# Full two-layer graph network kernel: degree counting, three edge passes, three node passes and the batch-norm rows, in raw Bass with hand-written semaphores

A Trainium2 kernel in raw Bass, reviewed for correctness before it was run.

## The reference

~~~python
import numpy as np
import jax
import jax.numpy as jnp
def _softmax(x, axis=-1):
    return jax.nn.softmax(x, axis=axis)
def _gelu(x):
    return jax.nn.gelu(x, approximate=True)
def _silu(x):
    return jax.nn.silu(x)
def _sigmoid(x):
    return jax.nn.sigmoid(x)
def _layernorm(x, axis=-1, eps=1e-05):
    m = jnp.mean(x, axis=axis, keepdims=True)
    v = jnp.var(x, axis=axis, keepdims=True)
    return (x - m) / jnp.sqrt(v + eps)
def _scatter_add(tgt, idx, src, axis=0):
    return tgt.at[idx].add(src)
def _segment_sum(src, seg, n):
    return jax.ops.segment_sum(src, seg, n)
kernel_name = 'mk_gnn_resnorm_d2_gnn_r64_f3cad3'
def setup_inputs(seed: int=0):
    np.random.seed(seed)
    _w = jnp.asarray
    def _rec_inputs():
        import jax
        import jax.numpy as jnp
        _gk = jax.random.key(seed)
        x = -0.0003713 + 1 * jax.random.normal(jax.random.fold_in(_gk, 1), (100000, 128), jnp.float32)
        src = jax.random.randint(jax.random.fold_in(_gk, 2), (50000,), 0, 100000, jnp.int32)
        dst = jax.random.randint(jax.random.fold_in(_gk, 3), (50000,), 0, 100000, jnp.int32)
        _o = jnp.argsort(dst, stable=True)
        src = src[_o]
        dst = dst[_o]
        edge_weight = jax.random.uniform(jax.random.fold_in(_gk, 13), (50000,), jnp.float32, 0.0, 0.999999)
        return (x, src, dst, edge_weight)
    x, src, dst, edge_weight = _rec_inputs()
    def _L0_gnn_setup():
        import jax, jax.numpy as jnp
        import numpy as np
        N = 100000
        E = 25000
        D = 128
        EPS = 1e-05
        def gcn_conv(x, W, b, src, dst, w, n):
            h = x @ W
            deg = jax.ops.segment_sum(w, dst, num_segments=n)
            dinv = jnp.where(deg > 0, deg ** (-0.5), 0.0)
            norm = dinv[src] * w * dinv[dst]
            out = jax.ops.segment_sum(h[src] * norm[:, None], dst, num_segments=n)
            return out + b
        def batch_norm(x, gamma, beta):
            m = x.mean(axis=0)
            v = x.var(axis=0)
            return gamma * (x - m) * jax.lax.rsqrt(v + EPS) + beta
        key = jax.random.key(seed)
        ks = jax.random.split(key, 10)
        x = jax.random.normal(ks[0], (N, D), dtype=jnp.float32)
        edge_index = jax.random.randint(ks[1], (2, E), 0, N, dtype=jnp.int64)
        edge_weight = jax.random.uniform(ks[2], (E,), dtype=jnp.float32)
        s = 1.0 / np.sqrt(D)
        W1 = jax.random.uniform(ks[3], (D, D), jnp.float32, -s, s)
        b1 = jax.random.uniform(ks[4], (D,), jnp.float32, -s, s)
        W2 = jax.random.uniform(ks[5], (D, D), jnp.float32, -s, s)
        b2 = jax.random.uniform(ks[6], (D,), jnp.float32, -s, s)
        g1 = jnp.ones((D,), jnp.float32)
        beta1 = jnp.zeros((D,), jnp.float32)
        g2 = jnp.ones((D,), jnp.float32)
        beta2 = jnp.zeros((D,), jnp.float32)
        return {'x': x, 'edge_index': edge_index, 'edge_weight': edge_weight, 'W1': W1, 'b1': b1, 'W2': W2, 'b2': b2, 'g1': g1, 'beta1': beta1, 'g2': g2, 'beta2': beta2}
    _L0_gnn_all = _L0_gnn_setup()
    _L0_gnn_in = {k: v for k, v in _L0_gnn_all.items() if k in ('W1', 'b1', 'W2', 'b2', 'g1', 'beta1', 'g2', 'beta2')}
    del _L0_gnn_all
    def _L1_gnn_setup():
        import jax, jax.numpy as jnp
        import numpy as np
        N_VAR, N_FAC, N_EDGE, D = (100000, 50000, 15625, 128)
        key = jax.random.key(seed)
        ks = jax.random.split(key, 8)
        return {'variables': jax.random.normal(ks[0], (N_VAR, D), dtype=jnp.float32), 'factors': jax.random.normal(ks[1], (N_FAC, D), dtype=jnp.float32), 'senders': jax.random.randint(ks[2], (N_EDGE,), 0, N_VAR), 'receivers': jax.random.randint(ks[3], (N_EDGE,), 0, N_FAC), 'Wm': jax.random.normal(ks[4], (2 * D, D), dtype=jnp.float32) * (1.0 / np.sqrt(2 * D)), 'bm': jnp.zeros((D,), dtype=jnp.float32), 'Wc': jax.random.normal(ks[5], (2 * D, D), dtype=jnp.float32) * (1.0 / np.sqrt(2 * D)), 'bc': jnp.zeros((D,), dtype=jnp.float32)}
    _L1_gnn_all = _L1_gnn_setup()
    _L1_gnn_in = {k: v for k, v in _L1_gnn_all.items() if k in ('factors', 'Wm', 'bm', 'Wc', 'bc')}
    del _L1_gnn_all
    return {'x': x, 'src': src, 'dst': dst, 'edge_weight': edge_weight, 'L0_gnn_W1': _L0_gnn_in['W1'], 'L0_gnn_b1': _L0_gnn_in['b1'], 'L0_gnn_W2': _L0_gnn_in['W2'], 'L0_gnn_b2': _L0_gnn_in['b2'], 'L0_gnn_g1': _L0_gnn_in['g1'], 'L0_gnn_beta1': _L0_gnn_in['beta1'], 'L0_gnn_g2': _L0_gnn_in['g2'], 'L0_gnn_beta2': _L0_gnn_in['beta2'], 'L1_gnn_factors': _L1_gnn_in['factors'], 'L1_gnn_Wm': _L1_gnn_in['Wm'], 'L1_gnn_bm': _L1_gnn_in['bm'], 'L1_gnn_Wc': _L1_gnn_in['Wc'], 'L1_gnn_bc': _L1_gnn_in['bc']}
def reference(x, src, dst, edge_weight, L0_gnn_W1, L0_gnn_b1, L0_gnn_W2, L0_gnn_b2, L0_gnn_g1, L0_gnn_beta1, L0_gnn_g2, L0_gnn_beta2, L1_gnn_factors, L1_gnn_Wm, L1_gnn_bm, L1_gnn_Wc, L1_gnn_bc):
    import jax
    import jax.numpy as jnp
    def _L0_gnn_ref(x, edge_index, edge_weight, W1, b1, W2, b2, g1, beta1, g2, beta2):
        import jax, jax.numpy as jnp
        import numpy as np
        N = 100000
        E = 25000
        D = 128
        EPS = 1e-05
        def gcn_conv(x, W, b, src, dst, w, n):
            h = x @ W
            deg = jax.ops.segment_sum(w, dst, num_segments=n)
            dinv = jnp.where(deg > 0, deg ** (-0.5), 0.0)
            norm = dinv[src] * w * dinv[dst]
            out = jax.ops.segment_sum(h[src] * norm[:, None], dst, num_segments=n)
            return out + b
        def batch_norm(x, gamma, beta):
            m = x.mean(axis=0)
            v = x.var(axis=0)
            return gamma * (x - m) * jax.lax.rsqrt(v + EPS) + beta
        loops = jnp.arange(N, dtype=edge_index.dtype)
        src = jnp.concatenate([edge_index[0], loops])
        dst = jnp.concatenate([edge_index[1], loops])
        w = jnp.concatenate([edge_weight, jnp.ones((N,), edge_weight.dtype)])
        h = gcn_conv(x, W1, b1, src, dst, w, N)
        h = jax.nn.relu(batch_norm(h, g1, beta1))
        h = gcn_conv(h, W2, b2, src, dst, w, N)
        h = jax.nn.relu(batch_norm(h, g2, beta2))
        return h
    def _L1_gnn_ref(variables, factors, senders, receivers, Wm, bm, Wc, bc):
        import jax, jax.numpy as jnp
        import numpy as np
        N_VAR, N_FAC, N_EDGE, D = (100000, 50000, 15625, 128)
        x_i = variables[senders]
        x_j = factors[receivers]
        x = jnp.concatenate([x_i, x_j], axis=-1)
        msg = jax.nn.relu(x @ Wm + bm)
        agg = jax.ops.segment_sum(msg, senders, num_segments=variables.shape[0])
        h = jnp.concatenate([variables, agg], axis=-1)
        h = jax.nn.relu(h @ Wc + bc)
        return variables + h
    edge_index = jnp.stack([src, dst])
    x = _layernorm(x + _L0_gnn_ref(x, edge_index, edge_weight, L0_gnn_W1, L0_gnn_b1, L0_gnn_W2, L0_gnn_b2, L0_gnn_g1, L0_gnn_beta1, L0_gnn_g2, L0_gnn_beta2), axis=-1)
    x = _layernorm(x + _L1_gnn_ref(x, L1_gnn_factors, src, dst, L1_gnn_Wm, L1_gnn_bm, L1_gnn_Wc, L1_gnn_bc), axis=-1)
    return x
_drawn_inputs = setup_inputs
def setup_inputs(seed=0):
    import zlib
    import numpy as np
    out = dict(_drawn_inputs(seed))
    spreads = {'L0_gnn_g1': (1.0, 0.2),
     'L0_gnn_beta1': (0.0, 0.1),
     'L0_gnn_g2': (1.0, 0.2),
     'L0_gnn_beta2': (0.0, 0.1),
     'L1_gnn_bm': (0.0, 0.748),
     'L1_gnn_bc': (0.0, 0.1)}
    factors = {'L0_gnn_b1': 8.0, 'L0_gnn_b2': 8.0}
    for name, (base, spread) in spreads.items():
        noise = np.random.default_rng([zlib.crc32(name.encode()), seed]).standard_normal(out[name].shape)
        drawn = base * np.exp(spread * noise) if base else spread * noise
        out[name] = jnp.asarray(drawn.astype(out[name].dtype))
    for name, factor in factors.items():
        out[name] = (out[name] * factor).astype(out[name].dtype)
    return out
~~~

## The kernel

A first version; none has passed the check yet.

The kernel computes a GCN block and a factor-graph block, each with a residual and a layer norm, over 100000 nodes and 50000 edges in groups of 512. In the GCN block it aggregates before applying each weight matrix. Edges of a group that share a key are merged by an equality matmul, so that each accumulating scatter names a row once and duplicates go to spare rows. Engines run double-buffered static and `Fori` trips, ordered by counting semaphores and by a per-group `Chain` on the Vector engine.

~~~python
from contextlib import ExitStack
import concourse.bass as bass
from concourse import mybir
F32 = mybir.dt.float32
BF16 = mybir.dt.bfloat16
I32 = mybir.dt.int32
ALU = mybir.AluOpType
ACT = mybir.ActivationFunctionType
N = 100000
E = 50000
FACTORS = 50000
D = 128
SLOTS = 4
GROUP = 128 * SLOTS
EPS = 1e-5
NODE_FULL, NODE_TAIL = N // GROUP, (N % GROUP) // SLOTS
EDGE_FULL, EDGE_TAIL = E // GROUP, (E % GROUP) // SLOTS
NODE_GROUPS, EDGE_GROUPS = NODE_FULL + 1, EDGE_FULL + 1
DEG_COLS = NODE_GROUPS * SLOTS
ACC_ROWS = N + GROUP
ZERO_COLS = ACC_ROWS * D // 128 // 48
DMA = 16
def wait(eng, sem, value):
    if not isinstance(value, int) or value > 0:
        eng.wait_ge(sem, value)
def sweep(eng, full, tail, step):
    step(0, 0, 0, 128)
    step(1, 0, 1, 128)
    with eng.Fori(1, full // 2) as turn:
        step(2 * turn, turn, 0, 128)
        step(2 * turn + 1, turn, 1, 128)
    if full % 2:
        step(full - 1, full // 2, 0, 128)
    step(full, full // 2, full % 2, tail)
def wait_apart(eng, C, *waits):
    waits = [(sem, v) for sem, v in waits if not isinstance(v, int) or v > 0]
    for sem, value in waits:
        eng.wait_ge(sem, value)
    if waits:
        eng.sem_inc(C["passed"], 1)
class Chain:
    def __init__(self, eng, sem):
        self.eng, self.sem, self.base, self.n, self.per = eng, sem, 0, 0, None
    def start(self, group):
        self.base, self.n = group * (self.per or 0), 0
    def link(self, ins, apart=None):
        ins.then_inc(self.sem, 1)
        self.n += 1
        if apart is None:
            self.eng.wait_ge(self.sem, self.base + self.n)
        else:
            wait_apart(self.eng, apart, (self.sem, self.base + self.n))
    def end(self):
        self.per = self.per or self.n
        assert self.n == self.per, (self.n, self.per)
def row_groups(x, group, partitions, cols):
    rows = x[bass.ds(group * GROUP, partitions * SLOTS), :]
    return rows.rearrange("(p s) c -> p s c", s=SLOTS)
def item_groups(x, group, partitions):
    return x[bass.ds(group * GROUP, partitions * SLOTS)].rearrange("(p s) -> p s", s=SLOTS)
def build(nc, x, src, dst, w, W1, b1, W2, b2, g1, beta1, g2, beta2, factors, Wm, bm, Wc, bc, out):
    top = ExitStack()
    with top:
        C = {}
        def keep(name, shape, dt=F32):
            C[name] = top.enter_context(nc.sbuf_tensor(name, shape, dt))
            return C[name]
        def dram(name, shape):
            return nc.dram_tensor(name, shape, F32).ap()
        scaled = dram("scaled", (N, D))
        table1 = dram("table1", (N, D + 1))
        table2 = dram("table2", (N, 2 * D))
        sums = [dram(f"sums{i}", (ACC_ROWS, D)) for i in range(3)]
        for name in ("ident", "W1", "W2", "Wm_i", "Wm_j", "Wc_x", "Wc_a"):
            keep(name, [128, 128])
        C["passed"] = top.enter_context(nc.semaphore("passed"))
        keep("one_row", [1, 128])
        keep("bm_row", [1, D])
        keep("bc_row", [1, D])
        keep("vectors", [D, 6])
        keep("earlier", [128, SLOTS, GROUP])
        keep("spare", [128, SLOTS], I32)
        keep("iota_lo", [128, 128])
        keep("iota_col", [128, DEG_COLS])
        keep("zero", [128, ZERO_COLS])
        keep("eps", [128, 1])
        keep("dinv", [128, DEG_COLS])
        keep("bn_rows1", [128, 2, D])
        keep("bn_rows2", [128, 2, D])
        keep("stats", [D, NODE_GROUPS * 6])
        setup(nc, C, W1, W2, Wm, Wc, bm, bc, (b1, g1, beta1, b2, g2, beta2))
        degrees(nc, C, dst, w, sums)
        scale_nodes(nc, C, x, scaled)
        edges(nc, C, "e1", 1, src, dst, w, scaled, sums[0], factors)
        nodes(nc, C, "n1", 1, x, scaled, sums[0], table1)
        norm_rows(nc, C, "m1", 0, C["bn_rows1"])
        edges(nc, C, "e2", 2, src, dst, w, table1, sums[1], factors)
        nodes(nc, C, "n2", 2, x, table1, sums[1], table2)
        norm_rows(nc, C, "m2", 3, C["bn_rows2"])
        edges(nc, C, "e3", 3, src, dst, w, table2, sums[2], factors)
        nodes(nc, C, "n3", 3, x, table2, sums[2], out)
def setup(nc, C, W1, W2, Wm, Wc, bm, bc, vectors):
    with ExitStack() as ctx:
        loaded = ctx.enter_context(nc.semaphore("setup_loaded"))
        filled = ctx.enter_context(nc.semaphore("setup_filled"))
        block = ctx.enter_context(nc.Block())
        @block.sync
        def _(sp):
            n = 0
            for name, part in (("W1", W1), ("W2", W2), ("Wm_i", Wm[0:D, :]), ("Wm_j", Wm[D:2 * D, :]),
                               ("Wc_x", Wc[0:D, :]), ("Wc_a", Wc[D:2 * D, :])):
                sp.dma_start(C[name][:, :], part).then_inc(loaded, DMA)
                n += 1
            for name, row in (("bm_row", bm), ("bc_row", bc)):
                sp.dma_start(C[name][:, :], row.rearrange("(o n) -> o n", o=1)).then_inc(loaded, DMA)
                n += 1
            for i, v in enumerate(vectors):
                sp.dma_start(C["vectors"][:, i:i + 1], v.rearrange("(n o) -> n o", o=1)).then_inc(loaded, DMA)
                n += 1
            sp.wait_ge(loaded, DMA * n)
        @block.gpsimd
        def _(pool):
            pool.memset(C["ident"][:, :], 0.0).then_inc(filled, 1)
            pool.memset(C["earlier"][:, :, :], 1.0).then_inc(filled, 1)
            pool.iota(C["spare"][:, :], pattern=[[1, SLOTS]], base=N, channel_multiplier=SLOTS)
            pool.iota(C["iota_lo"][:, :], pattern=[[1, 128]], base=0, channel_multiplier=0,
                      allow_small_or_imprecise_dtypes=True)
            pool.iota(C["iota_col"][:, :], pattern=[[1, DEG_COLS]], base=0, channel_multiplier=0,
                      allow_small_or_imprecise_dtypes=True)
            pool.wait_ge(filled, 2)
            pool.affine_select(out=C["ident"][:, :], in_=C["ident"][:, :], compare_op=ALU.not_equal, fill=1.0,
                               base=0, pattern=[[-1, 128]], channel_multiplier=1)
            for s in range(SLOTS):
                pool.affine_select(out=C["earlier"][:, s, :], in_=C["earlier"][:, s, :], compare_op=ALU.is_gt,
                                   fill=0.0, base=s, pattern=[[-1, GROUP]], channel_multiplier=SLOTS)
        @block.vector
        def _(dve):
            nc.vector.memset(C["one_row"][:, :], 1.0)
            nc.vector.memset(C["zero"][:, :], 0.0)
            nc.vector.memset(C["eps"][:, :], EPS)
def degrees(nc, C, dst, w, sums):
    HALF = DEG_COLS // 2
    with ExitStack() as ctx:
        sb = lambda name, shape, dt=F32: ctx.enter_context(nc.sbuf_tensor("d_" + name, shape, dt))
        sem = lambda name: ctx.enter_context(nc.semaphore("d_" + name))
        ids = [sb(f"ids{q}", [128, SLOTS], I32) for q in range(2)]
        ws = [sb(f"ws{q}", [128, SLOTS]) for q in range(2)]
        lo_i = sb("lo_i", [128, SLOTS], I32)
        hi_i = sb("hi_i", [128, SLOTS], I32)
        low2 = sb("low2", [128, SLOTS], I32)
        col_i = sb("col_i", [128, SLOTS], I32)
        lo = sb("lo", [128, SLOTS])
        col = sb("col", [128, SLOTS])
        part_b = sb("part_b", [128, SLOTS], BF16)
        parts = sb("parts", [128, 3, SLOTS])
        rest = sb("rest", [128, SLOTS])
        hot_lo = [sb(f"hot_lo{q}", [128, SLOTS, 3, 128], BF16) for q in range(2)]
        hot_col = [sb(f"hot_col{q}", [128, SLOTS, DEG_COLS], BF16) for q in range(2)]
        zero_b = sb("zero_b", [128, 512], BF16)
        positive = sb("positive", [128, DEG_COLS])
        root = sb("root", [128, DEG_COLS])
        deg = [ctx.enter_context(nc.psum_tensor(f"d_deg{i}", [128, 512], F32)) for i in range(2)]
        loaded = [sem(f"loaded{q}") for q in range(2)]
        chain_sem, hot_ready, hot_used = sem("chain"), sem("hot_ready"), sem("hot_used")
        zero_ready, zeroed, rooted, clamped = sem("zero_ready"), sem("zeroed"), sem("rooted"), sem("clamped")
        block = ctx.enter_context(nc.Block())
        @block.sync
        def _(sp):
            def step(g, turn, q, P):
                wait(sp, hot_ready, g - 1)
                sp.dma_start(ids[q][0:P, :], item_groups(dst, g, P)).then_inc(loaded[q], DMA)
                sp.dma_start(ws[q][0:P, :], item_groups(w, g, P)).then_inc(loaded[q], DMA)
            sweep(sp, EDGE_FULL, EDGE_TAIL, step)
        @block.scalar
        def _(act):
            for s in sums:
                flat = s.rearrange("r c -> (r c)").rearrange("(p k c) -> p k c", p=128, c=ZERO_COLS)
                for k in range(48):
                    act.dma_start(flat[:, k, :], C["zero"][:, :]).then_inc(zeroed, DMA)
            act.wait_ge(clamped, 1)
            nc.scalar.activation(root[:, :], C["dinv"][:, :], ACT.Sqrt).then_inc(rooted, 1)
            act.wait_ge(zeroed, DMA * 48 * 3)
        @block.vector
        def _(dve):
            ch = Chain(dve, chain_sem)
            nc.vector.memset(zero_b[:, :], 0.0).then_inc(zero_ready, 1)
            def step(g, turn, q, P):
                ch.start(g)
                wait(dve, hot_ready, g)
                dve.wait_ge(loaded[q], 2 * DMA * turn + 2 * DMA)
                nc.vector.tensor_scalar(lo_i[0:P, :], ids[q][0:P, :], 2, 127, ALU.logical_shift_right, ALU.bitwise_and)
                nc.vector.tensor_scalar(hi_i[0:P, :], ids[q][0:P, :], 9, 2, ALU.logical_shift_right, ALU.logical_shift_left)
                nc.vector.tensor_scalar(low2[0:P, :], ids[q][0:P, :], 3, None, ALU.bitwise_and)
                ch.link(nc.vector.tensor_copy(part_b[0:P, :], ws[q][0:P, :]))
                nc.vector.tensor_copy(parts[0:P, 0, :], part_b[0:P, :])
                ch.link(nc.vector.tensor_tensor(col_i[0:P, :], hi_i[0:P, :], low2[0:P, :], ALU.bitwise_or))
                nc.vector.tensor_copy(lo[0:P, :], lo_i[0:P, :])
                nc.vector.tensor_copy(col[0:P, :], col_i[0:P, :])
                ch.link(nc.vector.tensor_tensor(rest[0:P, :], ws[q][0:P, :], parts[0:P, 0, :], ALU.subtract))
                ch.link(nc.vector.tensor_copy(part_b[0:P, :], rest[0:P, :]))
                ch.link(nc.vector.tensor_copy(parts[0:P, 1, :], part_b[0:P, :]))
                ch.link(nc.vector.tensor_tensor(parts[0:P, 2, :], rest[0:P, :], parts[0:P, 1, :], ALU.subtract))
                wait(dve, hot_used, g - 1)
                for s in range(SLOTS):
                    nc.vector.tensor_scalar(hot_col[q][0:P, s, :], C["iota_col"][0:P, :], col[0:P, s:s + 1], None,
                                            ALU.is_equal)
                    for k in range(3):
                        last = nc.vector.tensor_scalar(hot_lo[q][0:P, s, k, :], C["iota_lo"][0:P, :], lo[0:P, s:s + 1],
                                                       parts[0:P, k, s:s + 1], ALU.is_equal, ALU.mult)
                last.then_inc(hot_ready, 1)
                ch.end()
            sweep(dve, EDGE_FULL, EDGE_TAIL, step)
            dve.wait_ge(hot_used, EDGE_GROUPS + 1)
            ch.start(EDGE_GROUPS)
            nc.vector.tensor_scalar(C["dinv"][:, 0:HALF], deg[0][:, 0:HALF], 1.0, None, ALU.add)
            ch.link(nc.vector.tensor_scalar(C["dinv"][:, HALF:], deg[1][:, 0:HALF], 1.0, None, ALU.add))
            ch.link(nc.vector.tensor_scalar(positive[:, :], C["dinv"][:, :], 0.0, None, ALU.is_gt))
            ch.link(nc.vector.scalar_tensor_tensor(C["dinv"][:, :], C["dinv"][:, :], 1.0, positive[:, :],
                                                   ALU.subtract, ALU.mult))
            ch.link(nc.vector.tensor_scalar(C["dinv"][:, :], C["dinv"][:, :], 1.0, None, ALU.add))
            nc.vector.memset(root[:, 0:1], 0.0).then_inc(clamped, 1)
            dve.wait_ge(rooted, 1)
            ch.link(nc.vector.reciprocal(root[:, :], root[:, :]))
            ch.link(nc.vector.tensor_tensor(C["dinv"][:, :], root[:, :], positive[:, :], ALU.mult))
        @block.tensor
        def _(pe):
            pe.wait_ge(zero_ready, 1)
            for i in range(2):
                nc.tensor.matmul(deg[i][:, 0:HALF], zero_b[:, 0:128], zero_b[:, 0:HALF], start=True, stop=False)
            def step(g, turn, q, P):
                pe.wait_ge(hot_ready, g + 1)
                for s in range(SLOTS):
                    for k in range(3):
                        for i in range(2):
                            last = nc.tensor.matmul(deg[i][:, 0:HALF], hot_lo[q][0:P, s, k, :],
                                                    hot_col[q][0:P, s, i * HALF:(i + 1) * HALF], start=False,
                                                    stop=False)
                last.then_inc(hot_used, 1)
            sweep(pe, EDGE_FULL, EDGE_TAIL, step)
            for i in range(2):
                last = nc.tensor.matmul(deg[i][:, 0:HALF], zero_b[:, 0:128], zero_b[:, 0:HALF], start=False, stop=True)
            last.then_inc(hot_used, 1)
def scale_nodes(nc, C, x, scaled):
    with ExitStack() as ctx:
        xin = [ctx.enter_context(nc.sbuf_tensor(f"s_in{q}", [128, SLOTS, D], F32)) for q in range(2)]
        xout = [ctx.enter_context(nc.sbuf_tensor(f"s_out{q}", [128, SLOTS, D], F32)) for q in range(2)]
        loaded = [ctx.enter_context(nc.semaphore(f"s_loaded{q}")) for q in range(2)]
        stored = [ctx.enter_context(nc.semaphore(f"s_stored{q}")) for q in range(2)]
        done = ctx.enter_context(nc.semaphore("s_done"))
        block = ctx.enter_context(nc.Block())
        @block.sync
        def _(sp):
            def step(g, turn, q, P):
                wait(sp, done, g - 1)
                sp.dma_start(xin[q][0:P], row_groups(x, g, P, D)).then_inc(loaded[q], DMA)
            sweep(sp, NODE_FULL, NODE_TAIL, step)
        @block.scalar
        def _(act):
            def step(g, turn, q, P):
                act.wait_ge(done, g + 1)
                act.dma_start(row_groups(scaled, g, P, D), xout[q][0:P]).then_inc(stored[q], DMA)
            sweep(act, NODE_FULL, NODE_TAIL, step)
            for q in range(2):
                act.wait_ge(stored[q], DMA * (NODE_GROUPS // 2))
        @block.vector
        def _(dve):
            def step(g, turn, q, P):
                dve.wait_ge(loaded[q], DMA * turn + DMA)
                wait(dve, stored[q], DMA * turn)
                d = C["dinv"][0:P, bass.ds(g * SLOTS, SLOTS)].unsqueeze(2).to_broadcast([P, SLOTS, D])
                nc.vector.tensor_tensor(xout[q][0:P], xin[q][0:P], d, ALU.mult).then_inc(done, 1)
            sweep(dve, NODE_FULL, NODE_TAIL, step)
def edges(nc, C, ph, kind, src, dst, w, table, sums, factors):
    cols = {1: D, 2: D + 1, 3: 2 * D}[kind]
    key_of = src if kind == 3 else dst
    LOADS = 5 if kind == 3 else 4
    with ExitStack() as ctx:
        sb = lambda name, shape, dt=F32: [ctx.enter_context(nc.sbuf_tensor(f"{ph}_{name}{q}", shape, dt)) for q in range(2)]
        one = lambda name, shape, dt=F32: ctx.enter_context(nc.sbuf_tensor(f"{ph}_{name}", shape, dt))
        ps = lambda name: [ctx.enter_context(nc.psum_tensor(f"{ph}_{name}{q}", [128, GROUP], F32)) for q in range(2)]
        sem = lambda name: ctx.enter_context(nc.semaphore(f"{ph}_{name}"))
        from_id = sb("from", [128, SLOTS], I32)
        key = sb("key", [128, SLOTS], I32)
        keys = sb("keys", [128, GROUP], I32)
        wt = sb("w", [128, SLOTS])
        rows = sb("rows", [128, SLOTS, cols])
        equal = sb("equal", [128, SLOTS, GROUP])
        add_at = sb("add_at", [128, SLOTS], I32)
        summed = sb("summed", [128, SLOTS, D])
        key_f = one("key_f", [128, SLOTS])
        junk = one("junk", [128, SLOTS, GROUP], BF16)
        before = one("before", [128, SLOTS])
        away = one("away", [128, SLOTS])
        coef = one("coef", [128, SLOTS])
        ps_sum = ps("ps_sum")
        loaded = [sem(f"loaded{q}") for q in range(2)]
        gathered = [sem(f"gathered{q}") for q in range(2)]
        dve_chain, equal_ready = sem("dve_chain"), sem("equal_ready")
        combined, sum_ready, scattered, added_at = sem("combined"), sem("sum_ready"), sem("scattered"), sem("added_at")
        if kind >= 2:
            msg = sb("msg", [128, SLOTS, D])
            normed, msg_ready = sem("normed"), sem("msg_ready")
        if kind == 3:
            fac_id = sb("fac_id", [128, SLOTS], I32)
            dsts = sb("dsts", [128, SLOTS], I32)
            fac = sb("fac", [128, SLOTS, D])
            y = one("y", [128, SLOTS, D])
            st = one("st", [128, SLOTS, 6])
            mv = one("mv", [128, SLOTS, 2])
            sd = one("sd", [128, SLOTS])
            rstd = one("rstd", [128, SLOTS])
            v = sb("v", [128, SLOTS, D])
            vT = sb("vT", [128, GROUP])
            fT = sb("fT", [128, GROUP])
            ps_vT, ps_fT, ps_msg = ps("ps_vT"), ps("ps_fT"), ps("ps_msg")
            fac_ready, var_ready, sd_ready, v_ready = sem("fac_ready"), sem("var_ready"), sem("sd_ready"), sem("v_ready")
            turned, turned_out, mixed = sem("turned"), sem("turned_out"), sem("mixed")
        block = ctx.enter_context(nc.Block())
        @block.sync
        def _(sp):
            def step(g, turn, q, P):
                wait(sp, equal_ready, g - 1)
                W = P * SLOTS
                sp.dma_start(from_id[q][0:P, :], item_groups(src, g, P)).then_inc(loaded[q], DMA)
                sp.dma_start(key[q][0:P, :], item_groups(key_of, g, P)).then_inc(loaded[q], DMA)
                sp.dma_start(wt[q][0:P, :], item_groups(w, g, P)).then_inc(loaded[q], DMA)
                sp.dma_start(keys[q][0:P, 0:W], key_of[bass.ds(g * GROUP, W)].partition_broadcast(P))\
                    .then_inc(loaded[q], DMA)
                if kind == 3:
                    sp.dma_start(dsts[q][0:P, :], item_groups(dst, g, P)).then_inc(loaded[q], DMA)
            sweep(sp, EDGE_FULL, EDGE_TAIL, step)
        @block.gpsimd
        def _(pool):
            def scatter(g, q, P):
                wait_apart(pool, C, (sum_ready, g + 1), (added_at, g + 1), (scattered, DMA * SLOTS * g))
                for s in range(SLOTS):
                    pool.indirect_dma_start(out=sums, out_offset=bass.IndirectOffsetOnAxis(ap=add_at[q][0:P, s:s + 1], axis=0),
                                            in_=summed[q][0:P, s, :], in_offset=None, compute_op=ALU.add)\
                        .then_inc(scattered, DMA)
            def step(g, turn, q, P):
                wait_apart(pool, C, (loaded[q], LOADS * DMA * turn + LOADS * DMA),
                           (combined if kind == 1 else normed, g - 1))
                for s in range(SLOTS):
                    pool.indirect_dma_start(out=rows[q][0:P, s, :], out_offset=None, in_=table,
                                            in_offset=bass.IndirectOffsetOnAxis(ap=from_id[q][0:P, s:s + 1], axis=0))\
                        .then_inc(gathered[q], DMA)
                if kind == 3:
                    wait_apart(pool, C, (fac_ready, g + 1), (turned, g - 1))
                    for s in range(SLOTS):
                        pool.indirect_dma_start(out=fac[q][0:P, s, :], out_offset=None, in_=factors,
                                                in_offset=bass.IndirectOffsetOnAxis(ap=fac_id[q][0:P, s:s + 1], axis=0))\
                            .then_inc(gathered[q], DMA)
                if not isinstance(g, int) or g > 0:
                    scatter(g - 1, 1 - q, 128)
            sweep(pool, EDGE_FULL, EDGE_TAIL, step)
            scatter(EDGE_FULL, EDGE_FULL % 2, EDGE_TAIL)
            pool.wait_ge(scattered, DMA * SLOTS * EDGE_GROUPS)
        gathers = SLOTS * (2 if kind == 3 else 1)
        @block.vector
        def _(dve):
            ch = Chain(dve, dve_chain)
            bn = C["bn_rows2"] if kind == 3 else C["bn_rows1"]
            def step(g, turn, q, P):
                W = P * SLOTS
                ch.start(g)
                wait(dve, equal_ready if kind == 1 else normed if kind == 2 else v_ready, g)
                dve.wait_ge(loaded[q], LOADS * DMA * turn + LOADS * DMA)
                if kind == 3:
                    wait(dve, turned, g - 1)
                    nc.vector.tensor_scalar(fac_id[q][0:P, :], dsts[q][0:P, :], float(FACTORS - 1), None,
                                            ALU.min).then_inc(fac_ready, 1)
                nc.vector.tensor_copy(key_f[0:P, :], key[q][0:P, :])
                ch.link(nc.vector.tensor_tensor(away[0:P, :], C["spare"][0:P, :], key[q][0:P, :], ALU.subtract))
                for s in range(SLOTS):
                    last = nc.vector.scalar_tensor_tensor(junk[0:P, s, 0:W], keys[q][0:P, 0:W], key_f[0:P, s:s + 1],
                                                          C["earlier"][0:P, s, 0:W], ALU.is_equal, ALU.mult,
                                                          accum_out=before[0:P, s:s + 1])
                ch.link(last)
                ch.link(nc.vector.scalar_tensor_tensor(away[0:P, :], before[0:P, :], 0.0, away[0:P, :], ALU.is_gt, ALU.mult))
                wait(dve, scattered, DMA * SLOTS * (g - 1))
                nc.vector.tensor_tensor(add_at[q][0:P, :], away[0:P, :], key[q][0:P, :], ALU.add).then_inc(added_at, 1)
                dve.wait_ge(gathered[q], gathers * DMA * turn + gathers * DMA)
                if kind == 2:
                    ch.link(nc.vector.tensor_tensor(coef[0:P, :], wt[q][0:P, :], rows[q][0:P, :, D], ALU.mult))
                wait(dve, combined, g - 1)
                for s in range(SLOTS):
                    c = {1: wt[q], 2: coef, 3: None}[kind]
                    if c is None:
                        last = nc.vector.tensor_scalar(equal[q][0:P, s, 0:W], keys[q][0:P, 0:W], key_f[0:P, s:s + 1],
                                                       None, ALU.is_equal)
                    else:
                        last = nc.vector.tensor_scalar(equal[q][0:P, s, 0:W], keys[q][0:P, 0:W], key_f[0:P, s:s + 1],
                                                       c[0:P, s:s + 1], ALU.is_equal, ALU.mult)
                last.then_inc(equal_ready, 1)
                if kind == 2:
                    scale = bn[0:P, 0:1, :].to_broadcast([P, SLOTS, D])
                    shift = bn[0:P, 1:2, :].to_broadcast([P, SLOTS, D])
                    ch.link(nc.vector.tensor_tensor(msg[q][0:P], rows[q][0:P, :, 0:D], scale, ALU.mult))
                    ch.link(nc.vector.tensor_tensor(msg[q][0:P], msg[q][0:P], shift, ALU.add))
                    nc.vector.tensor_scalar(msg[q][0:P], msg[q][0:P], 0.0, None, ALU.max).then_inc(normed, 1)
                if kind == 3:
                    scale = bn[0:P, 0:1, :].to_broadcast([P, SLOTS, D])
                    shift = bn[0:P, 1:2, :].to_broadcast([P, SLOTS, D])
                    ch.link(nc.vector.tensor_tensor(y[0:P], rows[q][0:P, :, 0:D], scale, ALU.mult))
                    ch.link(nc.vector.tensor_tensor(y[0:P], y[0:P], shift, ALU.add))
                    nc.vector.scalar_tensor_tensor(y[0:P], y[0:P], 0.0, rows[q][0:P, :, D:2 * D], ALU.max, ALU.add)\
                        .then_inc(normed, 1)
                    dve.wait_ge(normed, g + 1)
                    for s in range(SLOTS):
                        last = nc.vector.bn_stats(st[0:P, s, :], y[0:P, s, :])
                    ch.link(last, apart=C)
                    for s in range(SLOTS):
                        last = nc.vector.bn_aggr(mv[0:P, s, :], st[0:P, s, :])
                    last.then_inc(var_ready, 1)
                    dve.wait_ge(sd_ready, g + 1)
                    ch.link(nc.vector.reciprocal(rstd[0:P, :], sd[0:P, :]))
                    wait(dve, turned, g - 1)
                    for s in range(SLOTS):
                        last = nc.vector.tensor_scalar(v[q][0:P, s, :], y[0:P, s, :], mv[0:P, s, 0:1],
                                                       rstd[0:P, s:s + 1], ALU.subtract, ALU.mult)
                    last.then_inc(v_ready, 1)
                ch.end()
            sweep(dve, EDGE_FULL, EDGE_TAIL, step)
        @block.tensor
        def _(pe):
            def step(g, turn, q, P):
                if kind == 3:
                    pe.wait_ge(v_ready, g + 1)
                    pe.wait_ge(gathered[q], gathers * DMA * turn + gathers * DMA)
                    wait(pe, turned_out, 2 * (g - 1))
                    for s in range(SLOTS):
                        nc.tensor.transpose(ps_vT[q][:, s * P:(s + 1) * P], v[q][0:P, s, :], C["ident"][0:P, 0:P])
                    for s in range(SLOTS):
                        last = nc.tensor.transpose(ps_fT[q][:, s * P:(s + 1) * P], fac[q][0:P, s, :],
                                                   C["ident"][0:P, 0:P])
                    last.then_inc(turned, 1)
                    pe.wait_ge(turned_out, 2 * g + 2)
                    wait(pe, msg_ready, g - 1)
                    for s in range(SLOTS):
                        o = ps_msg[q][0:P, s * D:(s + 1) * D]
                        nc.tensor.matmul(o, vT[q][:, s * P:(s + 1) * P], C["Wm_i"][:, :], start=True, stop=False)
                        nc.tensor.matmul(o, fT[q][:, s * P:(s + 1) * P], C["Wm_j"][:, :], start=False, stop=False)
                        last = nc.tensor.matmul(o, C["one_row"][:, 0:P], C["bm_row"][:, :], start=False, stop=True)
                    last.then_inc(mixed, 1)
                if kind == 1:
                    pe.wait_ge(gathered[q], gathers * DMA * turn + gathers * DMA)
                    m_rows = rows[q]
                elif kind == 2:
                    pe.wait_ge(normed, g + 1)
                    m_rows = msg[q]
                else:
                    pe.wait_ge(msg_ready, g + 1)
                    m_rows = msg[q]
                pe.wait_ge(equal_ready, g + 1)
                wait(pe, sum_ready, g - 1)
                for m in range(SLOTS):
                    for s in range(SLOTS):
                        last = nc.tensor.matmul(ps_sum[q][0:P, m * D:(m + 1) * D],
                                                equal[q][0:P, s, m:P * SLOTS:SLOTS], m_rows[0:P, s, 0:D],
                                                start=(s == 0), stop=(s == SLOTS - 1))
                last.then_inc(combined, 1)
            sweep(pe, EDGE_FULL, EDGE_TAIL, step)
        @block.scalar
        def _(act):
            def step(g, turn, q, P):
                W = P * SLOTS
                if kind == 3:
                    act.wait_ge(var_ready, g + 1)
                    nc.scalar.activation(sd[0:P, :], mv[0:P, :, 1], ACT.Sqrt, bias=C["eps"][0:P, :]).then_inc(sd_ready, 1)
                    act.wait_ge(turned, g + 1)
                    wait(act, mixed, g - 1)
                    nc.scalar.copy(vT[q][:, 0:W], ps_vT[q][:, 0:W]).then_inc(turned_out, 1)
                    nc.scalar.copy(fT[q][:, 0:W], ps_fT[q][:, 0:W]).then_inc(turned_out, 1)
                    act.wait_ge(mixed, g + 1)
                    wait(act, combined, g - 1)
                    nc.scalar.activation(msg[q][0:P].rearrange("p s c -> p (s c)"), ps_msg[q][0:P, :], ACT.Relu)\
                        .then_inc(msg_ready, 1)
                act.wait_ge(combined, g + 1)
                wait(act, scattered, DMA * SLOTS * (g - 1))
                nc.scalar.copy(summed[q][0:P].rearrange("p s c -> p (s c)"), ps_sum[q][0:P, :]).then_inc(sum_ready, 1)
            sweep(act, EDGE_FULL, EDGE_TAIL, step)
def nodes(nc, C, ph, kind, x, table, sums, out):
    in_cols = {1: D, 2: D + 1, 3: 2 * D}[kind]
    out_cols = {1: D + 1, 2: 2 * D, 3: D}[kind]
    LOADS = 2 if kind != 2 else 3
    Wt = {1: "W1", 2: "W2"}.get(kind)
    with ExitStack() as ctx:
        sb = lambda name, shape, dt=F32: [ctx.enter_context(nc.sbuf_tensor(f"{ph}_{name}{q}", shape, dt)) for q in range(2)]
        one = lambda name, shape, dt=F32: ctx.enter_context(nc.sbuf_tensor(f"{ph}_{name}", shape, dt))
        ps = lambda name: [ctx.enter_context(nc.psum_tensor(f"{ph}_{name}{q}", [128, GROUP], F32)) for q in range(2)]
        sem = lambda name: ctx.enter_context(nc.semaphore(f"{ph}_{name}"))
        rows = sb("rows", [128, SLOTS, in_cols])
        sin = sb("sin", [128, SLOTS, D])
        res = sb("res", [128, SLOTS, out_cols])
        z = sb("z", [128, SLOTS, D])
        zT = sb("zT", [128, GROUP])
        ps_zT, ps_out = ps("ps_zT"), ps("ps_out")
        loaded = [sem(f"loaded{q}") for q in range(2)]
        stored = [sem(f"stored{q}") for q in range(2)]
        chain_sem, z_ready, turned, turned_out = sem("chain"), sem("z_ready"), sem("turned"), sem("turned_out")
        mixed, res_ready, stats_done = sem("mixed"), sem("res_ready"), sem("stats_done")
        if kind != 3:
            ps_flat = ps("ps_flat")
            dinv_ready = sem("dinv_ready")
        else:
            y = sb("y", [128, SLOTS, D])
            st = one("st", [128, SLOTS, 6])
            mv = one("mv", [128, SLOTS, 2])
            sd = one("sd", [128, SLOTS])
            rstd = one("rstd", [128, SLOTS])
            mv2 = one("mv2", [128, SLOTS, 2])
            sd2 = one("sd2", [128, SLOTS])
            rstd2 = one("rstd2", [128, SLOTS])
            sT = sb("sT", [128, GROUP])
            ps_sT = ps("ps_sT")
            var_ready, sd_ready = sem("var_ready"), sem("sd_ready")
            var2_ready, sd2_ready, y_ready = sem("var2_ready"), sem("sd2_ready"), sem("y_ready")
        block = ctx.enter_context(nc.Block())
        @block.sync
        def _(sp):
            def step(g, turn, q, P):
                wait(sp, res_ready, g - 1)
                sp.dma_start(rows[q][0:P], row_groups(table, g, P, in_cols)).then_inc(loaded[q], DMA)
                sp.dma_start(sin[q][0:P], row_groups(sums, g, P, D)).then_inc(loaded[q], DMA)
                if kind == 2:
                    wait(sp, stored[q], DMA * turn)
                    sp.dma_start(res[q][0:P, :, D:2 * D], row_groups(x, g, P, D)).then_inc(loaded[q], DMA)
            sweep(sp, NODE_FULL, NODE_TAIL, step)
        @block.gpsimd
        def _(pool):
            def step(g, turn, q, P):
                pool.wait_ge(res_ready, g + 1)
                if kind == 2:
                    pool.wait_ge(loaded[q], LOADS * DMA * turn + LOADS * DMA)
                pool.dma_start(row_groups(out, g, P, out_cols), res[q][0:P]).then_inc(stored[q], DMA)
            sweep(pool, NODE_FULL, NODE_TAIL, step)
            for q in range(2):
                pool.wait_ge(stored[q], DMA * (NODE_GROUPS // 2))
        @block.vector
        def _(dve):
            ch = Chain(dve, chain_sem)
            bn = C["bn_rows2"] if kind == 3 else C["bn_rows1"]
            def step(g, turn, q, P):
                W = P * SLOTS
                ch.start(g)
                wait(dve, stats_done if kind != 3 else res_ready, g)
                dve.wait_ge(loaded[q], LOADS * DMA * turn + LOADS * DMA)
                scale = bn[0:P, 0:1, :].to_broadcast([P, SLOTS, D])
                shift = bn[0:P, 1:2, :].to_broadcast([P, SLOTS, D])
                dinv = C["dinv"][0:P, bass.ds(g * SLOTS, SLOTS)].unsqueeze(2).to_broadcast([P, SLOTS, D])
                if kind == 1:
                    wait(dve, turned, g - 1)
                    ch.link(nc.vector.tensor_tensor(z[q][0:P], rows[q][0:P], sin[q][0:P], ALU.add))
                    nc.vector.tensor_tensor(z[q][0:P], z[q][0:P], dinv, ALU.mult).then_inc(z_ready, 1)
                elif kind == 2:
                    wait(dve, turned, g - 1)
                    ch.link(nc.vector.tensor_tensor(z[q][0:P], rows[q][0:P, :, 0:D], scale, ALU.mult))
                    ch.link(nc.vector.tensor_tensor(z[q][0:P], z[q][0:P], shift, ALU.add))
                    ch.link(nc.vector.scalar_tensor_tensor(z[q][0:P], z[q][0:P], 0.0, dinv, ALU.max, ALU.mult))
                    ch.link(nc.vector.tensor_tensor(z[q][0:P], z[q][0:P], sin[q][0:P], ALU.add))
                    nc.vector.tensor_tensor(z[q][0:P], z[q][0:P], dinv, ALU.mult).then_inc(z_ready, 1)
                else:
                    ch.link(nc.vector.tensor_tensor(y[q][0:P], rows[q][0:P, :, 0:D], scale, ALU.mult))
                    ch.link(nc.vector.tensor_tensor(y[q][0:P], y[q][0:P], shift, ALU.add))
                    ch.link(nc.vector.scalar_tensor_tensor(y[q][0:P], y[q][0:P], 0.0, rows[q][0:P, :, D:2 * D],
                                                           ALU.max, ALU.add))
                    for s in range(SLOTS):
                        last = nc.vector.bn_stats(st[0:P, s, :], y[q][0:P, s, :])
                    ch.link(last, apart=C)
                    for s in range(SLOTS):
                        last = nc.vector.bn_aggr(mv[0:P, s, :], st[0:P, s, :])
                    last.then_inc(var_ready, 1)
                    dve.wait_ge(sd_ready, g + 1)
                    ch.link(nc.vector.reciprocal(rstd[0:P, :], sd[0:P, :]))
                    wait(dve, turned, g - 1)
                    for s in range(SLOTS):
                        last = nc.vector.tensor_scalar(z[q][0:P, s, :], y[q][0:P, s, :], mv[0:P, s, 0:1],
                                                       rstd[0:P, s:s + 1], ALU.subtract, ALU.mult)
                    last.then_inc(z_ready, 1)
                if kind != 3:
                    dve.wait_ge(mixed, g + 1)
                    nc.vector.bn_stats(C["stats"][:, bass.ds(g * 6, 6)], ps_flat[q][:, 0:W]).then_inc(stats_done, 1)
                    if kind == 1:
                        wait_apart(dve, C, (stored[q], DMA * turn))
                        nc.vector.tensor_copy(res[q][0:P, :, D], C["dinv"][0:P, bass.ds(g * SLOTS, SLOTS)])\
                            .then_inc(dinv_ready, 1)
                else:
                    dve.wait_ge(mixed, g + 1)
                    dve.wait_ge(z_ready, g + 1)
                    ch.link(nc.vector.scalar_tensor_tensor(y[q][0:P].rearrange("p s c -> p (s c)"), ps_out[q][0:P, :], 0.0,
                                                           z[q][0:P].rearrange("p s c -> p (s c)"), ALU.max, ALU.add))
                    for s in range(SLOTS):
                        last = nc.vector.bn_stats(st[0:P, s, :], y[q][0:P, s, :])
                    ch.link(last, apart=C)
                    for s in range(SLOTS):
                        last = nc.vector.bn_aggr(mv2[0:P, s, :], st[0:P, s, :])
                    last.then_inc(var2_ready, 1)
                    dve.wait_ge(sd2_ready, g + 1)
                    ch.link(nc.vector.reciprocal(rstd2[0:P, :], sd2[0:P, :]))
                    wait(dve, stored[q], DMA * turn)
                    for s in range(SLOTS):
                        last = nc.vector.tensor_scalar(res[q][0:P, s, :], y[q][0:P, s, :], mv2[0:P, s, 0:1],
                                                       rstd2[0:P, s:s + 1], ALU.subtract, ALU.mult)
                    last.then_inc(res_ready, 1)
                ch.end()
            sweep(dve, NODE_FULL, NODE_TAIL, step)
        @block.tensor
        def _(pe):
            def step(g, turn, q, P):
                W = P * SLOTS
                pe.wait_ge(z_ready, g + 1)
                wait(pe, turned_out, (2 if kind == 3 else 1) * (g - 1))
                for s in range(SLOTS):
                    last = nc.tensor.transpose(ps_zT[q][:, s * P:(s + 1) * P], z[q][0:P, s, :], C["ident"][0:P, 0:P])
                if kind == 3:
                    pe.wait_ge(loaded[q], LOADS * DMA * turn + LOADS * DMA)
                    for s in range(SLOTS):
                        last = nc.tensor.transpose(ps_sT[q][:, s * P:(s + 1) * P], sin[q][0:P, s, :],
                                                   C["ident"][0:P, 0:P])
                last.then_inc(turned, 1)
                pe.wait_ge(turned_out, (2 * g + 2) if kind == 3 else g + 1)
                wait(pe, res_ready, g - 1)
                if kind != 3:
                    wait(pe, stats_done, g - 1)
                    nc.tensor.matmul(ps_flat[q][:, 0:W], C[Wt][:, :], zT[q][:, 0:W], start=True, stop=True)
                for s in range(SLOTS):
                    o = ps_out[q][0:P, s * D:(s + 1) * D]
                    if kind != 3:
                        last = nc.tensor.matmul(o, zT[q][:, s * P:(s + 1) * P], C[Wt][:, :], start=True, stop=True)
                    else:
                        nc.tensor.matmul(o, zT[q][:, s * P:(s + 1) * P], C["Wc_x"][:, :], start=True, stop=False)
                        nc.tensor.matmul(o, sT[q][:, s * P:(s + 1) * P], C["Wc_a"][:, :], start=False, stop=False)
                        last = nc.tensor.matmul(o, C["one_row"][:, 0:P], C["bc_row"][:, :], start=False, stop=True)
                last.then_inc(mixed, 1)
            sweep(pe, NODE_FULL, NODE_TAIL, step)
        @block.scalar
        def _(act):
            def step(g, turn, q, P):
                W = P * SLOTS
                if kind == 3:
                    act.wait_ge(var_ready, g + 1)
                    nc.scalar.activation(sd[0:P, :], mv[0:P, :, 1], ACT.Sqrt, bias=C["eps"][0:P, :]).then_inc(sd_ready, 1)
                act.wait_ge(turned, g + 1)
                wait(act, mixed, g - 1)
                nc.scalar.copy(zT[q][:, 0:W], ps_zT[q][:, 0:W]).then_inc(turned_out, 1)
                if kind == 3:
                    nc.scalar.copy(sT[q][:, 0:W], ps_sT[q][:, 0:W]).then_inc(turned_out, 1)
                    act.wait_ge(var2_ready, g + 1)
                    nc.scalar.activation(sd2[0:P, :], mv2[0:P, :, 1], ACT.Sqrt, bias=C["eps"][0:P, :]).then_inc(sd2_ready, 1)
                else:
                    act.wait_ge(mixed, g + 1)
                    wait(act, stored[q], DMA * turn)
                    if kind == 1:
                        act.wait_ge(dinv_ready, g + 1)
                    nc.scalar.copy(res[q][0:P, :, 0:D], ps_out[q][0:P, :].rearrange("p (s c) -> p s c", c=D))\
                        .then_inc(res_ready, 1)
            sweep(act, NODE_FULL, NODE_TAIL, step)
def norm_rows(nc, C, ph, first, bn_rows):
    with ExitStack() as ctx:
        one = lambda name, shape: ctx.enter_context(nc.sbuf_tensor(f"{ph}_{name}", shape, F32))
        mv = one("mv", [D, 2])
        sd = one("sd", [D, 1])
        ss = one("ss", [D, 2])
        mb = one("mb", [D, 1])
        wide = one("wide", [D, 2, 128])
        pr = ctx.enter_context(nc.psum_tensor(f"{ph}_ps", [128, 2 * D], F32))
        sem = lambda name: ctx.enter_context(nc.semaphore(f"{ph}_{name}"))
        chain_sem, var_ready, sd_ready, wide_ready, rows_ready = (sem(n) for n in ("chain", "var", "sd", "wide", "rows"))
        block = ctx.enter_context(nc.Block())
        b, gamma, beta = (C["vectors"][:, first + i:first + i + 1] for i in range(3))
        @block.vector
        def _(dve):
            ch = Chain(dve, chain_sem)
            ch.start(0)
            nc.vector.bn_aggr(mv[:, :], C["stats"][:, :]).then_inc(var_ready, 1)
            dve.wait_ge(sd_ready, 1)
            ch.link(nc.vector.reciprocal(sd[:, :], sd[:, :]))
            ch.link(nc.vector.tensor_tensor(mb[:, :], mv[:, 0:1], b, ALU.add))
            ch.link(nc.vector.tensor_tensor(ss[:, 0:1], gamma, sd[:, :], ALU.mult))
            ch.link(nc.vector.tensor_tensor(mb[:, :], b, mb[:, :], ALU.subtract))
            ch.link(nc.vector.tensor_tensor(mb[:, :], mb[:, :], ss[:, 0:1], ALU.mult))
            ch.link(nc.vector.tensor_tensor(ss[:, 1:2], mb[:, :], beta, ALU.add))
            nc.vector.tensor_copy(wide[:, :, :], ss[:, :].unsqueeze(2).to_broadcast([D, 2, 128])).then_inc(wide_ready, 1)
            dve.wait_ge(rows_ready, 1)
            nc.vector.tensor_copy(bn_rows[:, :, :], pr[:, :].rearrange("p (a c) -> p a c", a=2))
        @block.scalar
        def _(act):
            act.wait_ge(var_ready, 1)
            nc.scalar.activation(sd[:, :], mv[:, 1:2], ACT.Sqrt, bias=C["eps"][:, :]).then_inc(sd_ready, 1)
        @block.tensor
        def _(pe):
            pe.wait_ge(wide_ready, 1)
            for i in range(2):
                last = nc.tensor.matmul(pr[:, i * D:(i + 1) * D], wide[:, i, :], C["ident"][:, :], start=True, stop=True)
            last.then_inc(rows_ready, 1)
_INS = ["x", "src", "dst", "edge_weight", "L0_gnn_W1", "L0_gnn_b1", "L0_gnn_W2", "L0_gnn_b2", "L0_gnn_g1",
        "L0_gnn_beta1", "L0_gnn_g2", "L0_gnn_beta2", "L1_gnn_factors", "L1_gnn_Wm", "L1_gnn_bm", "L1_gnn_Wc",
        "L1_gnn_bc"]
def kernel(**inputs):
    import numpy as _np
    import concourse.bacc as _bacc
    from concourse import mybir as _mybir
    from concourse.bass_utils import run_bass_kernel_spmd as _run
    nc = _bacc.Bacc("TRN2", target_bir_lowering=False, num_devices=1)
    arrays, args = {}, []
    for name in _INS:
        a = _np.ascontiguousarray(inputs[name])
        arrays[f"in_{name}"] = a
        args.append(nc.dram_tensor(f"in_{name}", a.shape, _mybir.dt.from_np(a.dtype), kind="ExternalInput").ap())
    out = nc.dram_tensor("out_0", (N, D), F32, kind="ExternalOutput").ap()
    build(nc, *args, out)
    r = _run(nc, [arrays], core_ids=[0])
    return r.results[0]["out_0"]
~~~

## The check

The check is the build for the chip, then a run in the instruction-level simulator with its race detector on. The run must end, and the outputs must be finite and agree with the reference within bounds. The ways it can end:

A. it passes
B. a data race: two accesses to the same memory (SBUF, PSUM or DRAM) that nothing orders, a PSUM bank conflict among them
C. a semaphore race: a wait that different increments can meet, or an increment or clear that is not ordered with a wait and can change what the wait sees
D. deadlock or hang: instructions wait on each other for ever, whether the build finds the cycle, the simulator stops, or the run times out
E. NaN or inf turns up in an output or on the way
F. wrong values: finite, but they differ from the reference by more than the check allows
G. a read of memory that was never written or still holds another tile's data, or an access out of bounds
H. the build refuses the kernel: no space, an operand or instruction that the hardware rules do not allow, or a check of the builder such as low-precision accumulation
I. the chip stops the program with an error

## The review, before the run

**Trip counts.** `NODE_FULL, NODE_TAIL` is 195, 40 and `EDGE_FULL, EDGE_TAIL` is 97, 84. `sweep` visits 196 and 98 groups, so each parity gets 98 and 49. The final waits `DMA * (NODE_GROUPS // 2)` and `DMA * SLOTS * EDGE_GROUPS` match. `hot_used` reaches 99, as `EDGE_GROUPS + 1` asks.

**Degrees.** Node n maps to partition (n>>2)&127 and column (n>>9)*4+(n&3), at most 783 of 784. This is the "(p s)" layout used later. Three bf16 parts carry the fp32 weight. Each bank holds one open accumulation group. The self-loop enters as +1. Safe.

**Edge buffers.**
- `from_id`, `key`, `keys` and `wt` are reloaded after `wait(sp, equal_ready, g - 1)`. `equal` follows the `gathered` wait, so both the gathers and the Vector reads are finished.
- `rows` is reused after `combined` (kind 1) or `normed` (kinds 2 and 3).
- `equal` and `msg` are reused after `combined` g-1, and `ps_sum` after `sum_ready` g-1.
- `summed` and `add_at` are reused after `scattered` 64*(g-1).
- `fac` is reused after `turned` g-1.

**Scatter.** Groups are serialised by `(scattered, DMA * SLOTS * g)`. Within a group the four accumulating DMAs are unordered. Their rows are distinct: the first holder of a key keeps it, and the others go to N+4p+s, at most 100511 of 100512 rows. This is safe by address. A detector that treats an indirect access as the whole tensor would object.

**Deadlock.** The pool issues gather g before scatter g-1. The Vector engine at group g needs only scatter g-2. The Scalar engine's wait on `combined` g+1 needs nothing from group g+1. No cycle was found in any kind.

**PSUM.** Edge kind 3 takes exactly eight banks. Several `start=True` groups share a bank, but one after another. The Trainium skill's PSUM page says such a start clears the bank's bits and not its data, so finished columns survive. Readers wait on the last matmul's increment.

**Same-engine hazards.** Within a block, dependent Vector operations are separated by `ch.link`, by a wait on the Vector engine's own semaphore such as `normed`, or by a round trip through another engine. `passed` is incremented by two engines, but nothing waits on it.

**Uninitialised reads.** The sums are zeroed in full (48*2094 = 100512 per partition), tables are written for all N rows, and tail widths agree (4*40 = 160, 4*84 = 336).

**Numerics, first layer.** Linear aggregation before W1 and W2 is valid, and the bias cancels in batch norm. The shift works out to beta - mean*scale. The reference adds x once, and `rows[q][0:P, :, D:2 * D]` adds it once. `min(dst, 49999)` reproduces JAX's clamped gather.

**Numerics, second layer: the least trusted place.** The reference helper ends with `return variables + h`, and the caller computes `_layernorm(x + _L1_gnn_ref(x, ...))`. The normalised quantity is therefore 2v + h.

In `nodes`, kind 3, z is v, because `tensor_scalar` with `ALU.subtract, ALU.mult` applies the mean and `rstd`. After `mixed` the kernel computes `scalar_tensor_tensor(y, ps_out, 0.0, z, ALU.max, ALU.add)`, which is relu(ps_out) + v. `bn_stats` follows at once, so LN(v + h) is stored.

Layer norm ignores a common scale, so halving h would also have been correct. Nothing does that: `Wc_x`, `Wc_a` and `bc_row` are loaded unscaled, `one_row` is 1.0, the identity is filled with 1.0, and the PSUM copies have no scale.

Size of the error: v has unit variance, and Wc has variance 1/256. For the roughly 61% of nodes with no outgoing edge, the pre-activation variance is about 0.51, which leaves h a variance near 0.17. LN(v+h) is about 0.92v + 0.92h', and LN(2v+h) is about 0.98v + 0.49h', with h' the centred h. The difference is about 0.19 rms on outputs of unit variance. It affects every row and stays finite.

Chances: A 3%, B 5%, C 2%, D 2%, E 1%, F 82%, G 1%, H 3%, I 1%.

Forecast: F

## The result

The version gave wrong values.

~~~text
output 0 (100000, 128): relative error 2.096e-01 (under 2e-2 is asked for); farthest at (67505, 113): 3.576948404312134 for 1.641498327255249
~~~

## The repair

A later version passed the same check. Against the failing version:

~~~diff
--- before.py
+++ after.py
@@ -504,6 +504,8 @@
             dinv_ready = sem("dinv_ready")
         else:
             y = sb("y", [128, SLOTS, D])
+            h = sb("h", [128, SLOTS, D])
+            h_ready = sem("h_ready")
             st = one("st", [128, SLOTS, 6])
             mv = one("mv", [128, SLOTS, 2])
             sd = one("sd", [128, SLOTS])
@@ -585,10 +587,9 @@
                         nc.vector.tensor_copy(res[q][0:P, :, D], C["dinv"][0:P, bass.ds(g * SLOTS, SLOTS)])\
                             .then_inc(dinv_ready, 1)
                 else:
-                    dve.wait_ge(mixed, g + 1)
+                    dve.wait_ge(h_ready, g + 1)
                     dve.wait_ge(z_ready, g + 1)
-                    ch.link(nc.vector.scalar_tensor_tensor(y[q][0:P].rearrange("p s c -> p (s c)"), ps_out[q][0:P, :], 0.0,
-                                                           z[q][0:P].rearrange("p s c -> p (s c)"), ALU.max, ALU.add))
+                    ch.link(nc.vector.scalar_tensor_tensor(y[q][0:P], z[q][0:P], 2.0, h[q][0:P], ALU.mult, ALU.add))
                     for s in range(SLOTS):
                         last = nc.vector.bn_stats(st[0:P, s, :], y[q][0:P, s, :])
                     ch.link(last, apart=C)
@@ -645,6 +646,10 @@
                 nc.scalar.copy(zT[q][:, 0:W], ps_zT[q][:, 0:W]).then_inc(turned_out, 1)
                 if kind == 3:
                     nc.scalar.copy(sT[q][:, 0:W], ps_sT[q][:, 0:W]).then_inc(turned_out, 1)
+                    act.wait_ge(mixed, g + 1)
+                    wait(act, res_ready, g - 1)
+                    nc.scalar.activation(h[q][0:P].rearrange("p s c -> p (s c)"), ps_out[q][0:P, :], ACT.Relu)\
+                        .then_inc(h_ready, 1)
                     act.wait_ge(var2_ready, g + 1)
                     nc.scalar.activation(sd2[0:P, :], mv2[0:P, :, 1], ACT.Sqrt, bias=C["eps"][0:P, :]).then_inc(sd2_ready, 1)
                 else:
~~~

## Which parts matter

Each of these was run through the same check:

- only the part of the repair at lines 507 to 507 (from `st = one("st", [128, SLOTS, 6])`) of the failing version: gave wrong values, as before
- the repair without its part at lines 588 to 591 (from `dve.wait_ge(mixed, g + 1)`) of the failing version: failed with a data race ("PsumBankConflict: PSUM bank conflict (core 0): DVE READ(n3_ps_out0) and the earlier Activation READ(n3_ps_out0) both use PSUM bank 2, partitions 0-31, and nothing orders them: the earlier instruction is Activation instruction #1817 and engine DVE is only synchronized with Activation instructions through #1816. Two engines may not access one 2048-byte PSUM bank within the same 32-partition quadrant at the same time, reads included and whether or not their bytes overlap (here partitions 0-127 on Activation and 0-127 on DVE): the bank is one single-ported R")
- the repair without its part at lines 648 to 648 (from `act.wait_ge(var2_ready, g + 1)`) of the failing version: deadlocked ("DeadlockException: Deadlock detected! / simulate(): machine quiescent with 45 timeline(s) still parked — deadlock: /   core 0 I-4138: parked on SemWait { wait: SyncWait { sync_type: semaphore, id: 201, ant_name: Some("n3_res_ready"), wait_mode: sem_ge_imm, wait_value: Some(1), wait_reg: None }, receive_overhead_ns: 8 }")

## Why

**The fault.** The factor-graph block in the reference ends with `return variables + h`. Its caller passes the normalised rows as `variables` and adds them again: `x = _layernorm(x + _L1_gnn_ref(x, ...), axis=-1)`. The last layer norm must therefore see 2v + h, with v the output of the first layer norm.

In `nodes` with `kind == 3`, v is held in `z`. After `mixed`, one Vector instruction builds the input of the second norm: `scalar_tensor_tensor(y[q][0:P]..., ps_out[q][0:P, :], 0.0, z[q][0:P]..., ALU.max, ALU.add)`. That is max(ps_out, 0) + z, or h + v. The inner residual is missing. `bn_stats`, `bn_aggr` and the final `tensor_scalar` then normalise this sum and store it.

**From there to the message.** Layer norm removes a common scale but not the ratio of v to h, and no other line restores that ratio. `Wc_x`, `Wc_a` and `bc_row` are loaded as given, and the copies out of PSUM carry no scale. A node with no outgoing edge has a pre-activation variance of about 128/256 + 0.01 = 0.51. Its relu has a variance near 0.17. The kernel stores about 0.92v + 0.92h', where the reference has about 0.98v + 0.49h' (h' is h centred). The difference is about 0.19 rms.

The check reports 2.096e-01 over all rows. Nodes with outgoing edges also carry messages in h, so a somewhat larger total is to be expected. The farthest element, 3.577 for 1.641, fits an overweighted positive h. These are estimates and were not run to the digit.

The first norm is right with a single x, because `_L0_gnn_ref` adds no residual of its own.

**The repair.** The correction is the factor 2.0 in `scalar_tensor_tensor(y[q][0:P], z[q][0:P], 2.0, h[q][0:P], ALU.mult, ALU.add)`, which computes 2v + h. The old instruction had already spent its two operations on max and add. The relu therefore moves to the Scalar engine, which writes the new buffer `h` and raises `h_ready`. This cures the fault: the arithmetic now matches the reference.

The new ordering holds by reading. Scalar waits for `mixed` g+1 before it reads `ps_out`. It waits for `res_ready` g-1 before it overwrites an `h` that the Vector engine read two groups earlier. Vector waits for `h_ready` g+1. The Tensor engine's existing `wait(pe, res_ready, g - 1)` still guards `ps_out`.

**What the partial runs decide.**
- The declarations of `h` and `h_ready` alone changed nothing: wrong values as before. They only supply storage and a semaphore.
- Without the Vector part, Scalar's new relu and Vector's old instruction both read `ps_out` after `mixed`, and nothing orders the two. The tool stopped on a `PsumBankConflict` over `n3_ps_out0`. This is a second fault made by half a repair, not the original one.
- Without the Scalar part, nothing increments `h_ready`. In code order, Vector's `dve.wait_ge(h_ready, g + 1)` stands before its increments of `var2_ready` and `res_ready`. Vector parks there at the first group, and Scalar parks at `act.wait_ge(var2_ready, g + 1)`. Whoever needs `n3_res_ready` to reach 1 parks as well, and that last wait is the one the message quotes.

So the Vector and Scalar parts must go in together.

**Not settled.** No run changes the weight of v alone while leaving the relu on the Vector engine. A smaller repair would be a separate Vector operation, ordered by `ch.link`, that adds `z` to `y` once more before `bn_stats`. It was not run.

## On a chip

Yes: the chip would execute the same instruction and store the layer norm of v + h in place of 2v + h, so the outputs would be finite and wrong by about a fifth. This rests on the kernel's code and the reference's formula, not on timing or on a checker rule.

## The review in hindsight

The review named the fault and the letter. The deciding step put the two formulas side by side: "The normalised quantity is therefore 2v + h", and then read the kernel's instruction as "relu(ps_out) + v".

It did not stop at the mismatch. It noted that layer norm forgives a common scale and looked for a compensating factor of one half. It closed that with `Wc_x`, `Wc_a`, `bc_row`, `one_row`, the identity and the unscaled PSUM copies.

It then sized the error at about 0.19 rms for nodes without outgoing edges. That is well above the bound and close to the measured 2.096e-01. The check reported no race or deadlock for this version, which agrees with its ordering arguments. No real flaw shows.

## What to carry to other kernels

When a reference nests helpers, expand the returned expression together with the caller's expression and count how often each residual enters, then count the same in the kernel. A norm at the end hides a common scale but not a wrong ratio between its terms, so look for a factor elsewhere before calling it a fault. When a repair moves a PSUM read to another engine, move the old read and the semaphore together: here one half alone gave a bank conflict and the other half a deadlock.
